# A change to a kernel

A Trainium2 kernel in raw Bass. Each change is traced through the code before it is run; then its result is given, and at the end why.

## The inputs

From the reference program:

~~~python
kernel_name = 'mk_adj_preln_d2_adj_r2_d45499'
_drawn_inputs = setup_inputs
def setup_inputs(seed: int=0):
    np.random.seed(seed)
    _w = jnp.asarray
    def _rec_inputs():
        import jax
        import jax.numpy as jnp
        _gk = jax.random.key(seed)
        x = -8.776e-05 + 1 * jax.random.normal(jax.random.fold_in(_gk, 1), (10000, 128), jnp.float32)
        _a = jax.random.bernoulli(jax.random.fold_in(_gk, 2), 0.0016, (10000, 10000))
        _a = jnp.logical_or(_a, jnp.eye(10000, dtype=bool))
        _af = _a.astype(jnp.float32)
        _af = _af * jax.random.uniform(jax.random.fold_in(_gk, 3), (10000, 10000), jnp.float32, 0.05, 1)
        adj = _af
        return (x, adj)
    x, adj = _rec_inputs()
    def _L0_gnn_setup():
        import jax, jax.numpy as jnp
        import numpy as np
        N_USER = 10000
        N_ITEM = 10000
        HID = 128
        key = jax.random.key(seed)
        k1, k2, k3, k4, k5, k6, k7 = jax.random.split(key, 7)
        scale = 1.0 / np.sqrt(HID)
        return {'user_feat': jax.random.normal(k1, (N_USER, HID), dtype=jnp.float32), 'item_feat': jax.random.normal(k2, (N_ITEM, HID), dtype=jnp.float32), 'adj': jax.random.uniform(k3, (N_USER, N_ITEM), dtype=jnp.float32), 'W_item': jax.random.uniform(k4, (HID, HID), dtype=jnp.float32, minval=-scale, maxval=scale), 'b_item': jax.random.uniform(k5, (HID,), dtype=jnp.float32, minval=-scale, maxval=scale), 'W_user': jax.random.uniform(k6, (HID, HID), dtype=jnp.float32, minval=-scale, maxval=scale), 'b_user': jax.random.uniform(k7, (HID,), dtype=jnp.float32, minval=-scale, maxval=scale)}
    _L0_gnn_all = _L0_gnn_setup()
    _L0_gnn_in = {k: v for k, v in _L0_gnn_all.items() if k in ('item_feat', 'W_item', 'b_item', 'W_user', 'b_user')}
    del _L0_gnn_all
    def _L1_gnn_setup():
        import jax, jax.numpy as jnp
        import numpy as np
        key = jax.random.key(seed)
        k1, k2, k3, k4 = jax.random.split(key, 4)
        N, F_in, F_out = (4096, 128, 128)
        x = jax.random.normal(k1, (N, F_in), dtype=jnp.float32)
        adj = jax.random.uniform(k2, (N, N), dtype=jnp.float32)
        lim = 1.0 / np.sqrt(F_in)
        W = jax.random.uniform(k3, (F_out, F_in), dtype=jnp.float32, minval=-lim, maxval=lim)
        b = jax.random.uniform(k4, (F_out,), dtype=jnp.float32, minval=-lim, maxval=lim)
        return {'x': x, 'adj': adj, 'W': W, 'b': b}
    _L1_gnn_all = _L1_gnn_setup()
    _L1_gnn_in = {k: v for k, v in _L1_gnn_all.items() if k in ('W', 'b')}
    del _L1_gnn_all
    return {'x': x, 'adj': adj, 'L0_gnn_item_feat': _L0_gnn_in['item_feat'], 'L0_gnn_W_item': _L0_gnn_in['W_item'], 'L0_gnn_b_item': _L0_gnn_in['b_item'], 'L0_gnn_W_user': _L0_gnn_in['W_user'], 'L0_gnn_b_user': _L0_gnn_in['b_user'], 'L1_gnn_W': _L1_gnn_in['W'], 'L1_gnn_b': _L1_gnn_in['b']}
def setup_inputs(seed=0):
    import zlib
    import numpy as np
    out = dict(_drawn_inputs(seed))
    spreads = {}
    factors = {}
    for name, (base, spread) in spreads.items():
        noise = np.random.default_rng([zlib.crc32(name.encode()), seed]).standard_normal(out[name].shape)
        drawn = base * np.exp(spread * noise) if base else spread * noise
        out[name] = jnp.asarray(drawn.astype(out[name].dtype))
    for name, factor in factors.items():
        out[name] = (out[name] * factor).astype(out[name].dtype)
    return out
~~~

## The kernel

This version passes the check below. Parts that the changes do not touch are left out, as marked.

~~~python
import concourse.bass as bass
from concourse import mybir
from contextlib import ExitStack
F32 = mybir.dt.float32
F32R = mybir.dt.float32r
ALU = mybir.AluOpType
ACT = mybir.ActivationFunctionType
N = 10000
F = 128
ROWS = 125
CHUNKS = 4
BLOCK = ROWS * CHUNKS
BLOCKS = N // BLOCK
GROUP = CHUNKS * BLOCK
SECTION = 4
SECTIONS = BLOCKS // SECTION
SLOTS = 4
PER_SLOT = BLOCKS // SLOTS
SPLITS = [8, 8, 12, 12, 12]
PARTED = max(SPLITS)
LATER = range(min(SPLITS), PARTED)
WHOLE = BLOCKS - PARTED
SCRATCH = 4096
HALF = GROUP // 2
RING = 4
LN_EPS = 1e-5
def done(n):
    return n + 1
def stored(n):
    return 16 * (n + 1)
def loaded(n):
    return 16 * n
def wait_alone(eng, semaphore, value, passed):
    eng.wait_ge(semaphore, value)
    eng.sem_inc(passed, 1)
def is_split(g, section):
    return g < SPLITS[section]
def halves_until(b, section):
    return 2 * (SECTION * sum(SPLITS[:section]) + SPLITS[section] * (b - SECTION * section))
def natives_until(b, section):
    return (SECTION * (BLOCKS * section - sum(SPLITS[:section]))
            + (BLOCKS - SPLITS[section]) * (b - SECTION * section))
def tensor_lead(g, section):
    layers = 2 if g < SECTION * section else 1
    return layers * (3 if is_split(g, section) else 4) * CHUNKS - (20 if is_split(g, section) else 12)
def column_blocks(section):
    known = SECTION * section
    last = [known - 1] if section else []
    natives = [g for g in range(known, BLOCKS) if not is_split(g, section)]
    out = natives[:2]
    left = [g for g in range(BLOCKS) if g not in out + last]
    n, lead = len(left), 0
    share = sum(tensor_lead(g, section) for g in left) / n
    for i in range(n):
        best = min(left, key=lambda g: (abs(lead + tensor_lead(g, section) - share * (i + 1)), g))
        left.remove(best)
        lead += tensor_lead(best, section)
        out.append(best)
    return out + last
def second_split(v, g):
    return v > 0
def second_blocks(v):
    return list(range(BLOCKS - SECTION * (v + 1), BLOCKS))
def splits_in(v):
    return sum(second_split(v, g) for g in second_blocks(v))
def halves_before(t, v):
    return (halves_until(BLOCKS, SECTIONS - 1)
            + 2 * (SECTION * sum(splits_in(u) for u in range(v)) + splits_in(v) * (t - SECTION * v)))
def natives_before(t, v):
    natives = [SECTION * (u + 1) - splits_in(u) for u in range(v + 1)]
    return natives_until(BLOCKS, SECTIONS - 1) + SECTION * sum(natives[:v]) + natives[v] * (t - SECTION * v)
def loads_before(section_index):
    return PER_SLOT * BLOCKS + SECTION * section_index * (section_index + 1) // 2
def gnn_two_layers(nc, x, adj_t, item_t, w_item_t, b_item4, w_user_t, b_user, w_out_t, b_out4, out):
    ctx = ExitStack()
    with ctx:
        def sb(name, shape, dt=F32):
            return ctx.enter_context(nc.sbuf_tensor(name, shape, dt))
        def bank(name):
            return ctx.enter_context(nc.psum_tensor(name, [128, 512], F32))
        def sem(name):
            return ctx.enter_context(nc.semaphore(name))
        x1_dram = nc.dram_tensor("x1_dram", (BLOCKS, ROWS, CHUNKS * F), F32, kind="Internal").ap()
        part_dram = nc.dram_tensor("part_dram", (BLOCKS, F, BLOCK), F32, kind="Internal").ap()
        h_high = sb("h_high", [ROWS, PARTED * CHUNKS * F], F32R)
        h_low = sb("h_low", [ROWS, PARTED * CHUNKS * F], F32R)
        h_whole = sb("h_whole", [ROWS, WHOLE * CHUNKS * F])
        s_high = sb("s_high", [ROWS, PARTED * CHUNKS * F], F32R)
        s_low = sb("s_low", [ROWS, PARTED * CHUNKS * F], F32R)
        s_whole = sb("s_whole", [ROWS, WHOLE * CHUNKS * F])
        adj_high = [sb(f"adj_high{i}", [ROWS, HALF], F32R) for i in range(RING)]
        adj_low = [sb(f"adj_low{i}", [ROWS, HALF], F32R) for i in range(RING)]
        d_sb = sb("d_sb", [ROWS, BLOCKS * CHUNKS])
        adj_sb = [sb(f"adj{i}", [128, GROUP]) for i in range(SLOTS)]
        acc = sb("acc", [128, GROUP])
        fold = sb("fold", [128, BLOCK])
        ident = sb("ident", [128, 128])
        ones_col = sb("ones_col", [128, 1])
        minus_half = sb("minus_half", [ROWS, CHUNKS])
        wu = sb("wu", [F, F])
        wo = sb("wo", [F, F])
        bu = sb("bu", [F, 1])
        bo_all = sb("bo_all", [ROWS, CHUNKS * F])
        x_in = sb("x_in", [ROWS, CHUNKS, F])
        normed = sb("normed", [ROWS, CHUNKS, F])
        x1 = sb("x1", [ROWS, CHUNKS, F])
        turned = sb("turned", [F, BLOCK])
        r_t = sb("r_t", [F, BLOCK])
        part = sb("part", [F, BLOCK])
        w_item = fold[:, 0:F]
        ones_row = fold[0:1, F:2 * F]
        items = [adj_sb[2], adj_sb[3], acc, adj_sb[2], adj_sb[3]]
        bi_all = x1[:, :, :].rearrange("p c f -> p (c f)")
        h_tmp = [normed[:, :, :].rearrange("p c f -> p (c f)"), x_in[:, :, :].rearrange("p c f -> p (c f)")]
        b_item_row, b_out_row = h_tmp[0][0:1, :], h_tmp[1][0:1, :]
        stats = {k: sb(f"stats_{k}", [ROWS, CHUNKS, 6]) for k in "u2"}
# ... lines 117 to 120 left out
        deg0 = sb("deg0", [ROWS, CHUNKS])
        deg1 = sb("deg1", [ROWS, CHUNKS])
        dpow = sb("dpow", [ROWS, CHUNKS])
        dcur = sb("dcur", [ROWS, CHUNKS])
        z1, z2, ps_u, ps_r, ps_h, ps_s, ps_d = (bank(n) for n in ("z1", "z2", "ps_u", "ps_r", "ps_h", "ps_s", "ps_d"))
        z_banks = [z1, z2]
        consts_in = sem("consts_in")
        consts_set = sem("consts_set")
        w_item_in = sem("w_item_in")
        bias_rows_in = sem("bias_rows_in")
        ident_zero = sem("ident_zero")
        item_in = [sem(f"item_in{i}") for i in range(len(items))]
        bias_mm = sem("bias_mm")
        bias_done = sem("bias_done")
        h_mm = sem("h_mm")
        h_done = sem("h_done")
        adj_in = [sem(f"adj_in{i}") for i in range(SLOTS)]
        highs_made = sem("highs_made")
        lows_made = sem("lows_made")
        halves_used = sem("halves_used")
        natives_used = sem("natives_used")
        row_sums = sem("row_sums")
        waits_passed = sem("waits_passed")
        STAGES = ("u_stats", "u_aggr", "u_var", "u_rstd", "u_shift", "u_norm", "u_turned", "u_relu", "u_added",
                  "z1_summed", "r_relu", "r_turned", "x1_made", "l2_stats", "l2_aggr", "l2_var", "l2_rstd", "l2_shift",
                  "h2_norm", "h2_turned", "h2_relu", "sup_mm", "sup_bias", "s_scaled", "s_high", "s_made",
                  "fold_half", "fold_made", "deg_mm", "deg_zero", "deg_safe", "deg_pow", "d_cur", "d_made",
                  "part_made", "zt_made", "zt_turned", "out_made")
        STAGES_DMA = ("xu_in", "xr_in", "x1_stored", "part_stored", "part_in", "x1_in", "out_stored")
        S = {n: sem(n) for n in STAGES + STAGES_DMA}
        part_zero = sem("part_zero")
        h_sum = sem("h_sum")
        h_high_made = sem("h_high_made")
        held_high = sem("held_high")
        held_low = sem("held_low")
        block = ctx.enter_context(nc.Block())
        def first_pass(eng, body):
            cuts = sorted({0, 1, PARTED, PARTED + 1} | {SECTION * q for q in range(1, SECTIONS + 1)})
            for lo, hi in zip(cuts[:-1], cuts[1:]):
                if hi - lo == 1:
                    body(lo, lo // SECTION, lo == 0)
                else:
                    with eng.Fori(lo, hi) as b:
                        body(b, lo // SECTION, False)
        def before_is_parted(b, section):
            return b <= PARTED if isinstance(b, int) else section < PARTED // SECTION
        def later_whole(g):
            return WHOLE - len(LATER) + g - LATER[0]
        def second_pass(eng, body):
            for t in range(SECTION):
                body(t, 0, t == 0, t % 2)
            for v in range(1, SECTIONS):
                with eng.Fori(SECTION * v, SECTION * (v + 1) - 1, 2) as t:
                    body(t, v, False, 0)
                    body(t + 1, v, False, 1)
        def whole_block(features, i):
            return features[:, i * CHUNKS * F:(i + 1) * CHUNKS * F]
        def h_of(i):
            return whole_block(s_whole, later_whole(i)) if i in LATER else h_tmp[i % 2]
        def second_loads(t, v, p):
            return loads_before(v) + (v + 1) * (t - SECTION * v) + p // SLOTS
        @block.sync
        def _(sp):
            sp.dma_start(w_item, w_item_t).then_inc(w_item_in, 16)
            for i in range(3):
                sp.dma_start(items[i][:, :], item_t[i]).then_inc(item_in[i], 16)
            for dst, src in ((b_item_row, b_item4), (b_out_row, b_out4)):
                sp.dma_start(dst, src).then_inc(bias_rows_in, 16)
            for dst, src in ((wu[:, :], w_user_t), (wo[:, :], w_out_t), (bu[:, :], b_user)):
                sp.dma_start(dst, src).then_inc(consts_in, 16)
            held_back = []
            def natives_up_to(section, p):
                return sum(not is_split(g, section) for g in column_blocks(section)[:p + 1])
            def pass1(b, section, first):
                for p, g in enumerate(column_blocks(section)):
                    if not (first and p < SLOTS):
                        wait_alone(sp, row_sums, BLOCKS * b + p - SLOTS + 1, waits_passed)
                        if p >= SLOTS:
                            natives = natives_until(b, section) + natives_up_to(section, p - SLOTS)
                        else:
                            natives = natives_until(b, section) - min(
                                BLOCKS - SPLITS[q] - natives_up_to(q, BLOCKS - SLOTS + p)
                                for q in (max(section - 1, 0), section))
                        if not first or natives > 0:
                            wait_alone(sp, natives_used, natives, waits_passed)
                    if first and p in (2, 3):
                        sp.wait_ge(h_mm, SLOTS * (p - 1))
                        sp.dma_start(items[p + 1][:, :], item_t[p + 1]).then_inc(item_in[p + 1], 16)
                        held_back.append((p, g))
                        if p == 3:
                            for q, h in held_back:
                                sp.wait_ge(h_mm, SLOTS * (q + 2))
                                sp.dma_start(adj_sb[q][:, :], adj_t[b, h]).then_inc(adj_in[q], 16)
                        continue
                    sp.dma_start(adj_sb[p % SLOTS][:, :], adj_t[b, g]).then_inc(adj_in[p % SLOTS], 16)
# ... lines 216 to 237 left out
        def _(pool):
# ... lines 239 to 247 left out
            pool.wait_ge(consts_set, 4)
            def power(dst, src, wait_on, signal, k):
                pool.wait_ge(S[wait_on], done(k + 1))
                pool.tensor_tensor(dst[:, :], src[:, :], minus_half[:, :], ALU.pow).then_inc(S[signal], 1)
            def load_x(dst, src, signal):
                pool.dma_start(dst[:, :, :].rearrange("p c f -> p (c f)"), src).then_inc(S[signal], 16)
            def end_of_block(e):
                load_x(x_in, x[e], "xr_in")
                power(dpow, deg1, "deg_safe", "deg_pow", e)
                power(rstd["2"], var["2"], "l2_var", "l2_rstd", e)
            def pass1(b, section, first):
                if first:
                    pool.wait_ge(h_high_made, PARTED)
                    pool.wait_ge(h_done, BLOCKS)
                else:
                    wait_alone(pool, S["u_norm"], done(b), waits_passed)
                    wait_alone(pool, S["x1_made"], done(b - 1), waits_passed)
                load_x(x_in, x[b], "xu_in")
                power(rstd["u"], var["u"], "u_var", "u_rstd", b)
                if not first:
                    wait_alone(pool, S["u_norm"], done(b + 1), waits_passed)
                    end_of_block(b - 1)
            def pass2(t, v, first, half):
                if first:
                    wait_alone(pool, S["x1_made"], done(BLOCKS - 1), waits_passed)
                    end_of_block(BLOCKS - 1)
                    pool.wait_ge(S["x1_stored"], stored(BLOCKS))
                    pool.wait_ge(S["part_stored"], loaded(BLOCKS))
                wait_alone(pool, S["zt_made"], done(t), waits_passed)
                pool.dma_start(part[:, :], part_dram[BLOCKS - 1 - t]).then_inc(S["part_in"], 16)
                wait_alone(pool, S["out_made"], done(t), waits_passed)
                load_x(x1, x1_dram[BLOCKS - 1 - t], "x1_in")
            first_pass(pool, pass1)
            second_pass(pool, pass2)
        @block.scalar
        def _(act):
            for name in ("u_relu", "r_relu", "h2_relu", "part_made", "u_norm", "h2_norm", "s_scaled", "s_high"):
                act.sem_inc(S[name], 1)
            for name in ("x1_stored", "out_stored"):
                act.sem_inc(S[name], 16)
            act.wait_ge(part_zero, 1)
            for b in range(SECTION):
                act.dma_start(part_dram[b], part[:, :]).then_inc(S["part_stored"], 16)
            act.wait_ge(consts_in, 48)
            for i in range(PARTED):
                act.wait_ge(h_sum, i + 1)
                act.activation(whole_block(h_high, i), h_of(i), ACT.Copy).then_inc(h_high_made, 1)
            def apply_norm(src, key, prefix, k, signal):
                act.wait_ge(S[prefix + "_shift"], done(k + 1))
                for c in range(CHUNKS):
# ... lines 298 to 300 left out
            def scale_s(e, split):
                act.wait_ge(S["sup_bias"], done(e + 1))
                for c in range(CHUNKS):
                    last = act.activation(normed[:, c, :], normed[:, c, :], ACT.Copy, scale=dcur[:, c:c + 1])
                last.then_inc(S["s_scaled"], 1)
                act.wait_ge(S["s_scaled"], done(e + 1))
                to = s_high[:, bass.ts(e, CHUNKS * F)] if split else s_whole[:, bass.ts(e - PARTED, CHUNKS * F)]
                act.activation(to, normed[:, :, :].rearrange("p c f -> p (c f)"), ACT.Copy).then_inc(S["s_high"], 1)
            def round_half(m, ring, p, half):
                if not isinstance(m, int) or m >= RING:
                    act.wait_ge(halves_used, m - RING + 1)
                act.activation(adj_high[ring % RING][:, :], adj_sb[p % SLOTS][0:ROWS, half * HALF:(half + 1) * HALF],
                               ACT.Copy).then_inc(highs_made, 1)
            def store_x1(e):
                act.wait_ge(S["s_made"], done(e + 1))
                act.dma_start(x1_dram[e], x1[:, :, :].rearrange("p c f -> p (c f)")).then_inc(S["x1_stored"], 16)
            def relu_h2(e):
                act.wait_ge(S["h2_turned"], done(e + 1))
                act.activation(turned[:, :], ps_h[:, 0:BLOCK], ACT.Relu).then_inc(S["h2_relu"], 1)
            def pass1(b, section, first):
                n = 0
                for p, g in enumerate(column_blocks(section)):
                    if p == 4:
                        if not first:
                            act.wait_ge(S["s_made"], done(b - 1))
                        apply_norm(x_in, "u", "u", b, "u_norm")
                    if p == 8:
                        act.wait_ge(S["u_turned"], done(b + 1))
                        if not first:
                            act.wait_ge(S["sup_mm"], done(b - 1))
                        act.activation(turned[:, :], ps_u[:, 0:BLOCK], ACT.Relu).then_inc(S["u_relu"], 1)
                    if p == 10 and not first:
                        apply_norm(x1, "2", "l2", b - 1, "h2_norm")
                    if p == 13 and not first:
                        act.wait_ge(S["u_added"], done(b + 1))
                        relu_h2(b - 1)
                    if p == 17 and not first:
                        scale_s(b - 1, before_is_parted(b, section))
                    if p == BLOCKS - 1 and not first:
                        store_x1(b - 1)
                    if is_split(g, section):
                        act.wait_ge(adj_in[p % SLOTS], 16 * (PER_SLOT * b + p // SLOTS + 1))
                        for half in range(2):
                            round_half(halves_until(b, section) + n, n, p, half)
                            n += 1
                if section:
                    act.wait_ge(S["z1_summed"], done(b - SECTION + 1))
                else:
                    act.wait_ge(halves_used, halves_until(b + 1, section))
                    act.wait_ge(natives_used, natives_until(b + 1, section))
                act.wait_ge(S["r_turned"], done(b))
                act.activation(r_t[:, :], z1[:, 0:BLOCK], ACT.Relu, bias=bu[:, 0:1]).then_inc(S["r_relu"], 1)
                if section:
                    act.wait_ge(halves_used, halves_until(b + 1, section))
                    act.wait_ge(natives_used, natives_until(b + 1, section))
                    act.wait_ge(S["part_stored"], loaded(b))
                    act.activation(part[:, :], z2[:, 0:BLOCK], ACT.Copy).then_inc(S["part_made"], 1)
                    act.wait_ge(S["part_made"], done(b - SECTION + 1))
                    act.dma_start(part_dram[b], part[:, :]).then_inc(S["part_stored"], 16)
            def store_out(t):
                act.wait_ge(S["out_made"], done(t + 1))
                act.dma_start(out[BLOCKS - 1 - t], normed[:, :, :].rearrange("p c f -> p (c f)")).then_inc(
                    S["out_stored"], 16)
            def pass2(t, v, first, half):
                if first:
# ... lines 366 to 368 left out
                    store_x1(BLOCKS - 1)
                    act.wait_ge(halves_used, halves_until(BLOCKS, SECTIONS - 1))
                    for g in range(WHOLE):
                        act.activation(whole_block(h_high, g), whole_block(s_whole, g), ACT.Copy).then_inc(held_high, 1)
                n = 0
                for p, g in enumerate(second_blocks(v)):
                    if p == min(9, SECTION * (v + 1) - 1) and not first:
                        store_out(t - 1)
                    if second_split(v, g):
                        act.wait_ge(adj_in[p % SLOTS], 16 * (second_loads(t, v, p) + 1))
                        for h in range(2):
                            round_half(halves_before(t, v) + n, n, p, h)
                            n += 1
# ... lines 382 to 386 left out
        def _(dve):
# ... lines 388 to 391 left out
            dve.memset(part[:, :], 0.0).then_inc(part_zero, 1)
            dve.wait_ge(bias_mm, 2)
            dve.tensor_copy(bi_all, ps_u[0:ROWS, :]).then_inc(bias_done, 1)
            dve.tensor_copy(bo_all[:, :], ps_h[0:ROWS, :]).then_inc(bias_done, 1)
            dve.wait_ge(bias_done, 2)
            for i in range(BLOCKS):
                ps = (ps_s, ps_r)[i % 2]
                dve.wait_ge(h_mm, i + 1)
                if i < PARTED:
                    dve.tensor_tensor(h_of(i), ps[0:ROWS, :], bi_all, ALU.add).then_inc(h_sum, 1)
                    dve.wait_ge(h_high_made, i + 1)
                    dve.tensor_tensor(whole_block(h_low, i), h_of(i), whole_block(h_high, i).bitcast(F32),
                                      ALU.subtract).then_inc(h_done, 1)
                else:
                    dve.tensor_tensor(whole_block(h_whole, i - PARTED), ps[0:ROWS, :], bi_all, ALU.add).then_inc(
                        h_done, 1)
            def ln_stats(src, key, n):
                for c in range(CHUNKS):
                    last = dve.bn_stats(stats[key][:, c, :], src[:, c, :])
                return last
            def ln_start(src, key, prefix, k):
                ln_stats(src, key, k).then_inc(S[prefix + "_stats"], 1)
                wait_alone(dve, S[prefix + "_stats"], done(k + 1), waits_passed)
                for c in range(CHUNKS):
                    last = dve.bn_aggr(mv[key][:, c, :], stats[key][:, c, :])
# ... lines 417 to 444 left out
            def support_bias(e):
                dve.wait_ge(S["sup_mm"], done(e + 1))
                dve.tensor_tensor(normed[:, :, :].rearrange("p c f -> p (c f)"), ps_s[0:ROWS, :], bo_all[:, :],
                                  ALU.add).then_inc(S["sup_bias"], 1)
            def second_features(e, split):
                if split:
                    at = bass.ts(e, CHUNKS * F)
                    wait_alone(dve, S["s_high"], done(e + 1), waits_passed)
                    dve.tensor_tensor(s_low[:, at], normed[:, :, :].rearrange("p c f -> p (c f)"),
                                      s_high[:, at].bitcast(F32), ALU.subtract)
                dve.wait_ge(S["s_scaled"], done(e + 1))
                dve.wait_ge(S["s_high"], done(e + 1))
                for c in range(CHUNKS):
                    last = dve.scalar_tensor_tensor(out=x1[:, c, :], in0=normed[:, c, :], scalar=dcur[:, c:c + 1],
                                                    in1=x1[:, c, :], op0=ALU.mult, op1=ALU.add)
                last.then_inc(S["s_made"], 1)
            def take_low(m, ring, p, half):
                if not isinstance(m, int) or m >= RING:
                    dve.wait_ge(halves_used, m - RING + 1)
                dve.wait_ge(highs_made, m + 1)
                dve.tensor_tensor(adj_low[ring % RING][:, :], adj_sb[p % SLOTS][0:ROWS, half * HALF:(half + 1) * HALF],
                                  adj_high[ring % RING][:, :].bitcast(F32), ALU.subtract).then_inc(lows_made, 1)
            def pass1(b, section, first):
                n = 0
                for p, g in enumerate(column_blocks(section)):
                    if p == 2:
                        dve.wait_ge(S["xu_in"], loaded(b + 1))
                        ln_start(x_in, "u", "u", b)
                    if p == 3:
                        ln_shift("u", "u", b)
                    if not first:
                        if p == 5:
                            degrees(b - 1)
                        if p == 7:
                            first_residual(b - 1)
                        if p == 8:
                            scales(b - 1)
                        if p == 9:
                            ln_shift("2", "l2", b - 1)
                        if p == 16:
                            support_bias(b - 1)
                        if p == 18:
                            second_features(b - 1, before_is_parted(b, section))
                    if is_split(g, section):
                        for half in range(2):
                            take_low(halves_until(b, section) + n, n, p, half)
                            n += 1
                    dve.wait_ge(adj_in[p % SLOTS], 16 * (PER_SLOT * b + p // SLOTS + 1))
                    if p == 1:
                        if not first:
                            dve.wait_ge(S["fold_made"], done(b))
                        dve.tensor_tensor(acc[0:ROWS, :], adj_sb[0][0:ROWS, :], adj_sb[1][0:ROWS, :], ALU.add).then_inc(
                            row_sums, 2)
                    if p > 1:
                        dve.wait_ge(row_sums, BLOCKS * b + p)
                        dve.tensor_tensor(acc[0:ROWS, :], acc[0:ROWS, :], adj_sb[p % SLOTS][0:ROWS, :], ALU.add).then_inc(
                            row_sums, 1)
                dve.wait_ge(row_sums, BLOCKS * (b + 1))
                dve.tensor_tensor(acc[0:ROWS, 0:HALF], acc[0:ROWS, 0:HALF], acc[0:ROWS, HALF:], ALU.add).then_inc(S["fold_half"], 1)
                dve.wait_ge(S["fold_half"], done(b + 1))
                dve.wait_ge(S["deg_mm"], done(b))
                dve.tensor_tensor(fold[0:ROWS, :], acc[0:ROWS, 0:BLOCK], acc[0:ROWS, BLOCK:HALF], ALU.add).then_inc(
                    S["fold_made"], 1)
            def take_sum(t, v, half):
                dve.wait_ge(halves_used, halves_before(t, v))
                dve.wait_ge(natives_used, natives_before(t, v))
                dve.wait_ge(S["part_in"], loaded(t))
                dve.wait_ge(S["zt_turned"], done(t - 1))
                dve.tensor_tensor(r_t[:, :], z_banks[half][:, 0:BLOCK], part[:, :], ALU.add).then_inc(
                    S["zt_made"], 1)
            def finish(t):
                dve.wait_ge(S["out_stored"], stored(t))
                wait_alone(dve, S["zt_turned"], done(t + 1), waits_passed)
                dve.tensor_copy(dcur[:, :], d_sb[:, bass.ts(BLOCKS - 1 - t, CHUNKS)]).then_inc(S["d_cur"], 1)
                dve.wait_ge(S["d_cur"], done(BLOCKS + t + 1))
                dve.wait_ge(S["x1_in"], loaded(t + 1))
                for c in range(CHUNKS):
                    last = dve.scalar_tensor_tensor(out=normed[:, c, :], in0=ps_r[0:ROWS, c * F:(c + 1) * F],
                                                    scalar=dcur[:, c:c + 1], in1=x1[:, c, :], op0=ALU.mult,
                                                    op1=ALU.add)
                last.then_inc(S["out_made"], 1)
            def pass2(t, v, first, half):
                if first:
# ... lines 528 to 533 left out
                    for g in range(WHOLE):
                        dve.wait_ge(held_high, g + 1)
                        dve.tensor_tensor(whole_block(h_low, g), whole_block(s_whole, g),
                                          whole_block(h_high, g).bitcast(F32), ALU.subtract).then_inc(held_low, 1)
                n = 0
                for p, g in enumerate(second_blocks(v)):
                    if p == 2 and not first:
                        take_sum(t, v, 1 - half)
                    if p == min(7, SECTION * (v + 1) - 1) and not first:
                        finish(t - 1)
                    if second_split(v, g):
                        for h in range(2):
                            take_low(halves_before(t, v) + n, n, p, h)
                            n += 1
            first_pass(dve, pass1)
# ... lines 549 to 552 left out
        def _(pe):
            for name in ("u_turned", "u_added", "z1_summed", "r_turned", "h2_turned", "sup_mm", "deg_mm",
                         "zt_turned"):
                pe.sem_inc(S[name], 1)
            pe.wait_ge(bias_rows_in, 32)
            pe.wait_ge(w_item_in, 16)
            pe.wait_ge(consts_set, 4)
            for ps, row in ((ps_u, b_item_row), (ps_h, b_out_row)):
                pe.matmul(ps[0:ROWS, :], ones_row[:, 0:ROWS], row, start=True, stop=True).then_inc(bias_mm, 1)
            for i in range(BLOCKS):
                ps = (ps_s, ps_r)[i % 2]
                if i % CHUNKS == 0:
                    pe.wait_ge(item_in[i // CHUNKS], 16)
                if i >= 2:
                    pe.wait_ge(h_done, i - 1)
                for c in range(CHUNKS):
                    at = (i % CHUNKS * CHUNKS + c) * ROWS
                    last = pe.matmul(ps[0:ROWS, c * F:(c + 1) * F], items[i // CHUNKS][:, at:at + ROWS], w_item,
                                     start=True, stop=True)
                last.then_inc(h_mm, 1)
            pe.wait_ge(consts_in, 48)
            pe.wait_ge(h_done, BLOCKS)
            def tile(features, i, c):
                at = (i * CHUNKS + c) * F
                return features[:, at:at + F]
            def native_products(z, features, i, p, starts, ends):
                for c in range(CHUNKS):
                    last = pe.matmul(z[:, 0:BLOCK], tile(features, i, c),
                                     adj_sb[p % SLOTS][0:ROWS, c * BLOCK:(c + 1) * BLOCK],
                                     start=starts and c == 0, stop=ends and c == CHUNKS - 1)
                return last
            def split_products(z, high, low, i, ring, half, starts, ends):
                a_high, a_low = adj_high[ring % RING], adj_low[ring % RING]
                for j in range(CHUNKS // 2):
                    c = half * CHUNKS // 2 + j
                    at = slice(j * BLOCK, (j + 1) * BLOCK)
                    pe.matmul(z[:, 0:BLOCK], tile(high, i, c), a_high[:, at], start=starts and c == 0, stop=False)
                    pe.matmul(z[:, 0:BLOCK], tile(low, i, c), a_high[:, at], start=False, stop=False)
                    last = pe.matmul(z[:, 0:BLOCK], tile(high, i, c), a_low[:, at], start=False,
                                     stop=ends and c == CHUNKS - 1)
                return last
            def turn_rows(ps, src, signal):
                for c in range(CHUNKS):
                    last = pe.transpose(ps[:, c * ROWS:(c + 1) * ROWS], src[:, c, :], ident[0:ROWS, 0:ROWS])
                last.then_inc(S[signal], 1)
# ... lines 598 to 608 left out
            def turn_r(e):
                pe.wait_ge(S["r_relu"], done(e + 1))
                pe.wait_ge(S["x1_made"], done(e))
                turn_back(ps_r, r_t, "r_turned")
            def turn_h2(e):
                pe.wait_ge(S["h2_norm"], done(e + 1))
                pe.wait_ge(S["h2_relu"], done(e))
                turn_rows(ps_h, normed, "h2_turned")
            def support(e):
                pe.wait_ge(S["h2_relu"], done(e + 1))
                pe.wait_ge(S["sup_bias"], done(e))
                for c in range(CHUNKS):
                    last = pe.matmul(ps_s[0:ROWS, c * F:(c + 1) * F], turned[:, c * ROWS:(c + 1) * ROWS], wo[:, :],
                                     start=True, stop=True)
                last.then_inc(S["sup_mm"], 1)
            def pass1(b, section, first):
                order = column_blocks(section)
                known = SECTION * section
                both = [p for p, g in enumerate(order) if g < known]
                n = 0
                if not first:
                    pe.wait_ge(S["r_relu"], done(b))
                for p, g in enumerate(order):
                    ends = p == BLOCKS - 1
                    pe.wait_ge(adj_in[p % SLOTS], 16 * (PER_SLOT * b + p // SLOTS + 1))
                    if p in both[:1]:
                        pe.wait_ge(S["part_made"], done(b - SECTION))
                        pe.wait_ge(S["s_made"], done(known - 1))
                    if ends and section:
                        pe.wait_ge(S["s_made"], done(known))
                    if is_split(g, section):
                        for half in range(2):
                            pe.wait_ge(lows_made, halves_until(b, section) + n + 1)
                            last = split_products(z1, h_high, h_low, g, n, half, p == 0, ends)
                            if ends and half and section:
                                last.then_inc(S["z1_summed"], 1)
                            if g < known:
                                last = split_products(z2, s_high, s_low, g, n, half, p == both[0], ends)
                            last.then_inc(halves_used, 1)
                            n += 1
                    else:
                        h, i = (s_whole, later_whole(g)) if g in LATER else (h_whole, g - PARTED)
                        last = native_products(z1, h, i, p, p == 0, ends)
                        if ends and section:
                            last.then_inc(S["z1_summed"], 1)
                        if g < known:
                            last = native_products(z2, s_whole, g - PARTED, p, p == both[0], ends)
                        last.then_inc(natives_used, 1)
                    if p == 5:
                        pe.wait_ge(S["u_norm"], done(b + 1))
                        pe.wait_ge(S["u_relu"], done(b))
                        turn_rows(ps_u, normed, "u_turned")
                    if p == 9:
                        pe.wait_ge(S["u_relu"], done(b + 1))
                        pe.matmul(z1[:, 0:BLOCK], wu[:, :], turned[:, :], start=False, stop=False).then_inc(
                            S["u_added"], 1)
                    if not first:
                        if p == 1:
                            degree_sums(b - 1)
                        if p == 4:
                            turn_r(b - 1)
                        if p == 10:
                            turn_h2(b - 1)
                        if p == 14:
                            support(b - 1)
            def pass2(t, v, first, half):
# ... lines 675 to 685 left out
                for p, g in enumerate(order):
# ... lines 687 to 691 left out
                    if second_split(v, g):
                        high, low, i = (s_high, s_low, g) if g < PARTED else (h_high, h_low, g - PARTED)
                        for h in range(2):
                            pe.wait_ge(lows_made, halves_before(t, v) + n + 1)
                            split_products(z, high, low, i, n, h, starts, ends).then_inc(halves_used, 1)
                            n += 1
                    else:
                        native_products(z, s_whole, g - PARTED, p, starts, ends).then_inc(natives_used, 1)
                    if first and p == 0:
                        turn_r(BLOCKS - 1)
                    if first and p == 1:
                        turn_h2(BLOCKS - 1)
                    if not first and p == 3:
                        turn_sum(t - 1)
            def turn_sum(t):
                pe.wait_ge(S["zt_made"], done(t + 1))
                pe.wait_ge(S["out_made"], done(t))
                turn_back(ps_r, r_t, "zt_turned")
            first_pass(pe, pass1)
            second_pass(pe, pass2)
            turn_sum(BLOCKS - 1)
def build(nc, shapes):
    def dram(name, shape, kind="ExternalInput"):
        return nc.dram_tensor(name, shape, F32, kind=kind).ap()
# ... lines 716 to 718 left out
def kernel(x, adj, L0_gnn_item_feat, L0_gnn_W_item, L0_gnn_b_item, L0_gnn_W_user, L0_gnn_b_user, L1_gnn_W, L1_gnn_b):
# ... lines 720 to 722 left out
    def by_chunks(a):
        return np.ascontiguousarray(a.reshape(BLOCKS, CHUNKS, ROWS, F).transpose(0, 2, 1, 3)).reshape(
            BLOCKS, ROWS, CHUNKS * F)
# ... lines 726 to 728 left out
    arrays = {
# ... lines 730 to 734 left out
        "in_b_item": np.tile(np.asarray(L0_gnn_b_item), CHUNKS).reshape(1, CHUNKS * F),
# ... lines 736 to 738 left out
        "in_b_out": np.tile(np.asarray(L1_gnn_b), CHUNKS).reshape(1, CHUNKS * F),
# ... lines 740 to 746 left out
~~~

## The check

Each version is built for the chip and then run in the instruction-level simulator with its race detector on. The run must end, and the outputs must be finite and agree with the reference within bounds. A version can fail by a data race, a semaphore race, a deadlock, NaN or inf, wrong values, a read of memory that it has not written, or a refusal by the build. The simulator fills memory that was never written with NaN and refuses most reads of bytes that still belong to an earlier tile.

## Change 1, to the kernel above

~~~diff
--- before.py
+++ after.py
@@ -16,11 +16,12 @@
 SECTIONS = BLOCKS // SECTION
 SLOTS = 4
 PER_SLOT = BLOCKS // SLOTS
-SPLITS = [8, 8, 12, 12, 12]
-PARTED = max(SPLITS)
-LATER = range(min(SPLITS), PARTED)
+PARTED = 12
+FRESH = [(), (), (), (12, 13, 14, 16), (12, 13, 14, 16)]
+SPLITS = [held + len(fresh) for held, fresh in zip([8, 8, PARTED, PARTED, PARTED], FRESH)]
+LATER = range(SPLITS[0], PARTED)
 WHOLE = BLOCKS - PARTED
-SCRATCH = 4096
+SCRATCH = 1024
 HALF = GROUP // 2
 RING = 4
 LN_EPS = 1e-5
@@ -34,7 +35,10 @@
     eng.wait_ge(semaphore, value)
     eng.sem_inc(passed, 1)
 def is_split(g, section):
-    return g < SPLITS[section]
+    return g < SPLITS[section] - len(FRESH[section]) or g in FRESH[section]
+def fresh_before(b, section):
+    per_block = [sum(2 if g < SECTION * q else 1 for g in fresh) for q, fresh in enumerate(FRESH)]
+    return SECTION * sum(per_block[:section]) + per_block[section] * (b - SECTION * section)
 def halves_until(b, section):
     return 2 * (SECTION * sum(SPLITS[:section]) + SPLITS[section] * (b - SECTION * section))
 def natives_until(b, section):
@@ -52,7 +56,9 @@
     n, lead = len(left), 0
     share = sum(tensor_lead(g, section) for g in left) / n
     for i in range(n):
-        best = min(left, key=lambda g: (abs(lead + tensor_lead(g, section) - share * (i + 1)), g))
+        turn = (i + 2) * len(FRESH[section]) // n > sum(g in FRESH[section] for g in out)
+        choice = [g for g in left if (g in FRESH[section]) == turn]
+        best = min(choice or left, key=lambda g: (abs(lead + tensor_lead(g, section) - share * (i + 1)), g))
         left.remove(best)
         lead += tensor_lead(best, section)
         out.append(best)
@@ -93,7 +99,8 @@
         d_sb = sb("d_sb", [ROWS, BLOCKS * CHUNKS])
         adj_sb = [sb(f"adj{i}", [128, GROUP]) for i in range(SLOTS)]
         acc = sb("acc", [128, GROUP])
-        fold = sb("fold", [128, BLOCK])
+        fresh_high = [sb(f"fresh_high{i}", [ROWS, CHUNKS * F], F32R) for i in range(2)]
+        fresh_low = [sb(f"fresh_low{i}", [ROWS, CHUNKS * F], F32R) for i in range(2)]
         ident = sb("ident", [128, 128])
         ones_col = sb("ones_col", [128, 1])
         minus_half = sb("minus_half", [ROWS, CHUNKS])
@@ -107,6 +114,7 @@
         turned = sb("turned", [F, BLOCK])
         r_t = sb("r_t", [F, BLOCK])
         part = sb("part", [F, BLOCK])
+        fold = turned
         w_item = fold[:, 0:F]
         ones_row = fold[0:1, F:2 * F]
         items = [adj_sb[2], adj_sb[3], acc, adj_sb[2], adj_sb[3]]
@@ -124,6 +132,7 @@
         dcur = sb("dcur", [ROWS, CHUNKS])
         z1, z2, ps_u, ps_r, ps_h, ps_s, ps_d = (bank(n) for n in ("z1", "z2", "ps_u", "ps_r", "ps_h", "ps_s", "ps_d"))
         z_banks = [z1, z2]
+        h_banks = [ps_s, ps_r, z1, z2]
         consts_in = sem("consts_in")
         consts_set = sem("consts_set")
         w_item_in = sem("w_item_in")
@@ -133,10 +142,11 @@
         bias_mm = sem("bias_mm")
         bias_done = sem("bias_done")
         h_mm = sem("h_mm")
-        h_done = sem("h_done")
         adj_in = [sem(f"adj_in{i}") for i in range(SLOTS)]
         highs_made = sem("highs_made")
         lows_made = sem("lows_made")
+        fresh_highs = sem("fresh_highs")
+        fresh_lows = sem("fresh_lows")
         halves_used = sem("halves_used")
         natives_used = sem("natives_used")
         row_sums = sem("row_sums")
@@ -151,6 +161,7 @@
         part_zero = sem("part_zero")
         h_sum = sem("h_sum")
         h_high_made = sem("h_high_made")
+        h_low_made = sem("h_low_made")
         held_high = sem("held_high")
         held_low = sem("held_low")
         block = ctx.enter_context(nc.Block())
@@ -164,6 +175,10 @@
                         body(b, lo // SECTION, False)
         def before_is_parted(b, section):
             return b <= PARTED if isinstance(b, int) else section < PARTED // SECTION
+        def fresh_features(g, section):
+            if g not in FRESH[section]:
+                return []
+            return [(0, h_whole, g - PARTED)] + ([(1, s_whole, g - PARTED)] if g < SECTION * section else [])
         def later_whole(g):
             return WHOLE - len(LATER) + g - LATER[0]
         def second_pass(eng, body):
@@ -184,8 +199,6 @@
             sp.dma_start(w_item, w_item_t).then_inc(w_item_in, 16)
             for i in range(3):
                 sp.dma_start(items[i][:, :], item_t[i]).then_inc(item_in[i], 16)
-            for dst, src in ((b_item_row, b_item4), (b_out_row, b_out4)):
-                sp.dma_start(dst, src).then_inc(bias_rows_in, 16)
             for dst, src in ((wu[:, :], w_user_t), (wo[:, :], w_out_t), (bu[:, :], b_user)):
                 sp.dma_start(dst, src).then_inc(consts_in, 16)
             held_back = []
@@ -258,7 +271,7 @@
             def pass1(b, section, first):
                 if first:
                     pool.wait_ge(h_high_made, PARTED)
-                    pool.wait_ge(h_done, BLOCKS)
+                    pool.wait_ge(h_low_made, PARTED)
                 else:
                     wait_alone(pool, S["u_norm"], done(b), waits_passed)
                     wait_alone(pool, S["x1_made"], done(b - 1), waits_passed)
@@ -285,6 +298,8 @@
                 act.sem_inc(S[name], 1)
             for name in ("x1_stored", "out_stored"):
                 act.sem_inc(S[name], 16)
+            for dst, src in ((b_item_row, b_item4), (b_out_row, b_out4)):
+                act.dma_start(dst, src).then_inc(bias_rows_in, 16)
             act.wait_ge(part_zero, 1)
             for b in range(SECTION):
                 act.dma_start(part_dram[b], part[:, :]).then_inc(S["part_stored"], 16)
@@ -319,6 +334,7 @@
                 act.activation(turned[:, :], ps_h[:, 0:BLOCK], ACT.Relu).then_inc(S["h2_relu"], 1)
             def pass1(b, section, first):
                 n = 0
+                fresh_used = 0
                 for p, g in enumerate(column_blocks(section)):
                     if p == 4:
                         if not first:
@@ -338,7 +354,13 @@
                         scale_s(b - 1, before_is_parted(b, section))
                     if p == BLOCKS - 1 and not first:
                         store_x1(b - 1)
+                    for layer, features, i in fresh_features(g, section):
+                        act.wait_ge(halves_used, halves_until(b, section) + fresh_used)
+                        act.activation(fresh_high[layer][:, :], whole_block(features, i), ACT.Copy).then_inc(
+                            fresh_highs, 1)
                     if is_split(g, section):
+                        if g in FRESH[section]:
+                            fresh_used = n + 2
                         act.wait_ge(adj_in[p % SLOTS], 16 * (PER_SLOT * b + p // SLOTS + 1))
                         for half in range(2):
                             round_half(halves_until(b, section) + n, n, p, half)
@@ -372,7 +394,7 @@
                         act.activation(whole_block(h_high, g), whole_block(s_whole, g), ACT.Copy).then_inc(held_high, 1)
                 n = 0
                 for p, g in enumerate(second_blocks(v)):
-                    if p == min(9, SECTION * (v + 1) - 1) and not first:
+                    if p == (9 if v > 1 else 7 if v else 3) and not first:
                         store_out(t - 1)
                     if second_split(v, g):
                         act.wait_ge(adj_in[p % SLOTS], 16 * (second_loads(t, v, p) + 1))
@@ -395,16 +417,16 @@
             dve.tensor_copy(bo_all[:, :], ps_h[0:ROWS, :]).then_inc(bias_done, 1)
             dve.wait_ge(bias_done, 2)
             for i in range(BLOCKS):
-                ps = (ps_s, ps_r)[i % 2]
+                to = h_of(i) if i < PARTED else whole_block(h_whole, i - PARTED)
+                if 2 <= i < PARTED:
+                    dve.wait_ge(h_low_made, i - 1)
                 dve.wait_ge(h_mm, i + 1)
-                if i < PARTED:
-                    dve.tensor_tensor(h_of(i), ps[0:ROWS, :], bi_all, ALU.add).then_inc(h_sum, 1)
-                    dve.wait_ge(h_high_made, i + 1)
-                    dve.tensor_tensor(whole_block(h_low, i), h_of(i), whole_block(h_high, i).bitcast(F32),
-                                      ALU.subtract).then_inc(h_done, 1)
-                else:
-                    dve.tensor_tensor(whole_block(h_whole, i - PARTED), ps[0:ROWS, :], bi_all, ALU.add).then_inc(
-                        h_done, 1)
+                dve.tensor_tensor(to, h_banks[i % 4][0:ROWS, :], bi_all, ALU.add).then_inc(h_sum, 1)
+                j = i - 1
+                if 0 <= j < PARTED:
+                    dve.wait_ge(h_high_made, j + 1)
+                    dve.tensor_tensor(whole_block(h_low, j), h_of(j), whole_block(h_high, j).bitcast(F32),
+                                      ALU.subtract).then_inc(h_low_made, 1)
             def ln_stats(src, key, n):
                 for c in range(CHUNKS):
                     last = dve.bn_stats(stats[key][:, c, :], src[:, c, :])
@@ -466,6 +488,7 @@
                                   adj_high[ring % RING][:, :].bitcast(F32), ALU.subtract).then_inc(lows_made, 1)
             def pass1(b, section, first):
                 n = 0
+                fresh = 0
                 for p, g in enumerate(column_blocks(section)):
                     if p == 2:
                         dve.wait_ge(S["xu_in"], loaded(b + 1))
@@ -485,6 +508,11 @@
                             support_bias(b - 1)
                         if p == 18:
                             second_features(b - 1, before_is_parted(b, section))
+                    for layer, features, i in fresh_features(g, section):
+                        fresh += 1
+                        wait_alone(dve, fresh_highs, fresh_before(b, section) + fresh, waits_passed)
+                        dve.tensor_tensor(fresh_low[layer][:, :], whole_block(features, i),
+                                          fresh_high[layer][:, :].bitcast(F32), ALU.subtract).then_inc(fresh_lows, 1)
                     if is_split(g, section):
                         for half in range(2):
                             take_low(halves_until(b, section) + n, n, p, half)
@@ -502,7 +530,8 @@
                 dve.wait_ge(row_sums, BLOCKS * (b + 1))
                 dve.tensor_tensor(acc[0:ROWS, 0:HALF], acc[0:ROWS, 0:HALF], acc[0:ROWS, HALF:], ALU.add).then_inc(S["fold_half"], 1)
                 dve.wait_ge(S["fold_half"], done(b + 1))
-                dve.wait_ge(S["deg_mm"], done(b))
+                dve.wait_ge(S["u_added"], done(b + 1))
+                dve.wait_ge(S["sup_mm"], done(b))
                 dve.tensor_tensor(fold[0:ROWS, :], acc[0:ROWS, 0:BLOCK], acc[0:ROWS, BLOCK:HALF], ALU.add).then_inc(
                     S["fold_made"], 1)
             def take_sum(t, v, half):
@@ -537,9 +566,9 @@
                                           whole_block(h_high, g).bitcast(F32), ALU.subtract).then_inc(held_low, 1)
                 n = 0
                 for p, g in enumerate(second_blocks(v)):
-                    if p == 2 and not first:
+                    if p == (2 if v else 0) and not first:
                         take_sum(t, v, 1 - half)
-                    if p == min(7, SECTION * (v + 1) - 1) and not first:
+                    if p == (7 if v else 1) and not first:
                         finish(t - 1)
                     if second_split(v, g):
                         for h in range(2):
@@ -560,18 +589,19 @@
             for ps, row in ((ps_u, b_item_row), (ps_h, b_out_row)):
                 pe.matmul(ps[0:ROWS, :], ones_row[:, 0:ROWS], row, start=True, stop=True).then_inc(bias_mm, 1)
             for i in range(BLOCKS):
-                ps = (ps_s, ps_r)[i % 2]
+                ps = h_banks[i % 4]
                 if i % CHUNKS == 0:
                     pe.wait_ge(item_in[i // CHUNKS], 16)
-                if i >= 2:
-                    pe.wait_ge(h_done, i - 1)
+                if i >= 4:
+                    pe.wait_ge(h_sum, i - 3)
                 for c in range(CHUNKS):
                     at = (i % CHUNKS * CHUNKS + c) * ROWS
                     last = pe.matmul(ps[0:ROWS, c * F:(c + 1) * F], items[i // CHUNKS][:, at:at + ROWS], w_item,
                                      start=True, stop=True)
                 last.then_inc(h_mm, 1)
             pe.wait_ge(consts_in, 48)
-            pe.wait_ge(h_done, BLOCKS)
+            pe.wait_ge(h_low_made, PARTED)
+            pe.wait_ge(h_sum, BLOCKS)
             def tile(features, i, c):
                 at = (i * CHUNKS + c) * F
                 return features[:, at:at + F]
@@ -626,6 +656,7 @@
                 known = SECTION * section
                 both = [p for p, g in enumerate(order) if g < known]
                 n = 0
+                fresh = 0
                 if not first:
                     pe.wait_ge(S["r_relu"], done(b))
                 for p, g in enumerate(order):
@@ -637,13 +668,19 @@
                     if ends and section:
                         pe.wait_ge(S["s_made"], done(known))
                     if is_split(g, section):
+                        by_layer = [(h_high, h_low, g), (s_high, s_low, g)]
+                        for layer, _, _ in fresh_features(g, section):
+                            by_layer[layer] = (fresh_high[layer], fresh_low[layer], 0)
+                            fresh += 1
+                        if g in FRESH[section]:
+                            wait_alone(pe, fresh_lows, fresh_before(b, section) + fresh, waits_passed)
                         for half in range(2):
                             pe.wait_ge(lows_made, halves_until(b, section) + n + 1)
-                            last = split_products(z1, h_high, h_low, g, n, half, p == 0, ends)
+                            last = split_products(z1, *by_layer[0], n, half, p == 0, ends)
                             if ends and half and section:
                                 last.then_inc(S["z1_summed"], 1)
                             if g < known:
-                                last = split_products(z2, s_high, s_low, g, n, half, p == both[0], ends)
+                                last = split_products(z2, *by_layer[1], n, half, p == both[0], ends)
                             last.then_inc(halves_used, 1)
                             n += 1
                     else:
@@ -701,7 +738,7 @@
                         turn_r(BLOCKS - 1)
                     if first and p == 1:
                         turn_h2(BLOCKS - 1)
-                    if not first and p == 3:
+                    if not first and p == min(3, SECTION * (v + 1) - 3):
                         turn_sum(t - 1)
             def turn_sum(t):
                 pe.wait_ge(S["zt_made"], done(t + 1))
~~~

### Trace

1. The hunks in order:
 - Constants: `PARTED = 12`, `FRESH`, `SPLITS` = [8, 8, 12, 16, 16], `LATER` = 8..11, `SCRATCH` 4096 to 1024.
 - `is_split`, `fresh_before` and the order made by `column_blocks`.
 - Buffers: `fold` becomes `turned`; two `fresh_high` and two `fresh_low` are added. `h_banks` = ps_s, ps_r, z1, z2.
 - Semaphores: `h_done` goes; `fresh_highs`, `fresh_lows` and `h_low_made` come.
 - Bias row DMAs move from sync to scalar; pool waits on `h_low_made`.
 - Scalar: fresh copies and the `store_out` position. Vector: pipelined h loop, fresh lows, new waits before `fold`, positions of `take_sum` and `finish`.
 - Tensor: four h banks, fresh operands, position of `turn_sum`.

2. Space, bytes per partition. h/s split features: 4 × 24576 = 98304. Whole features: 2 × 16384 = 32768. Rings: 8 × 4000 = 32000. Adjacency slots: 32000. `acc`: 8000. `d_sb`: 320. Fresh: 4 × 2048 = 8192. Running total 211584. `ident`, `wu`, `wo`: 1536. `bo_all`, `x_in`, `normed`, `x1`: 8192. `turned`, `r_t`, `part`: 6000. `ones_col`, `minus_half`, `bu`: 24. That gives 227336, plus 192 for stats and 64 for deg0, deg1, dpow and dcur: 227592. Lines 117 to 120 hide a few [125, 4]-sized tensors of perhaps 200 bytes. The Trainium skill's SBUF page gives 224 KiB = 229376; less 1024 of scratch leaves 228352. About 500 bytes remain before padding; 32-byte padding of the odd sizes costs roughly 300. It fits narrowly, provided `SCRATCH` is what the unprinted lines reserve.

3. Is 1024 bytes of scratch enough for pool DMAs? These are 125 rows of 2048 bytes or 128 of 2000, a few in flight. The printed lines give no demand above it; the builder's use is unseen.

4. `h` loop on the vector engine. i=0: waits `h_mm` 1, writes h_tmp[0], `h_sum` 1. i=1: writes h_tmp[1], then j=0 waits `h_high_made` 1 and makes low 0. i=2: waits `h_low_made` 1 before overwriting h_tmp[0]; low 0 was issued at i=1, and its reader on scalar finished before `h_high_made` 1. i=8..11 write s_whole 4..7. i=12 writes h_whole 0 and makes low 11, so `h_low_made` reaches 12. Every wait has an earlier increment.

5. Are h banks overwritten too soon? PE at i=4 waits `h_sum` 1, the read of bank 0; at i=19 it waits 16, the read for i=15. Before pass 1 it waits `h_sum` 20, so z1 and z2 are drained; `bias_mm` used ps_u and ps_h. Each group of column slices starts and stops within itself. Closed.

6. `x_in` doubles as h_tmp[1]. Pool now waits `h_high_made` 12 and `h_low_made` 12; sums from i=12 on touch h_whole only. Bias rows land in `normed` and `x_in` by scalar DMAs with `bias_rows_in` 32 in all; PE waits 32 and vector waits `bias_mm` 2 before writing those bytes. `acc` as items[2] is read up to i=11, and vector writes it after `h_mm` 20. Fine.

7. `fold = turned`. `w_item` and `ones_row` lie in it; the first other writer is `u_relu` of block 0, which waits `u_turned`, issued on PE after all h products. In block b, vector writes `fold` after `u_added` done(b+1) = b+2, which is the initial 1 plus b+1 additions, and after `sup_mm` done(b) = b+1, which is 1 plus supports 0..b-1. These close both PE readers of `turned` and, through them, both scalar writers. The removed `deg_mm` wait: `degree_sums(b-1)` is at PE p=1, before `support(b-1)` at p=14, and the skill's tensor-engine page says MATMULs complete in program order. In block b+1, scalar rewrites `turned` at p=8 after `u_turned`, from PE p=5, after `degree_sums(b)` at p=1. After block 19, `relu_h2` follows `turn_h2(19)` at p=1; the call of `degree_sums(19)` is unprinted.

8. Does the new fold wait hang? Vector reaches it after row sum 20; PE's p=9 and p=14 need only earlier steps of scalar and vector. No cycle.

9. Order in section 3: known = 12, last [11], natives 15, 17, 18, 19, out [15, 17], n = 17. `(i + 2) * 4 // 17` reaches 1, 2, 3, 4 at i = 3, 7, 11, 15, so fresh blocks sit at p = 5, 9, 13, 17. Section 4: out [17, 18], last [15], the same positions. Sections 0 to 2 have `turn` false and keep their order. All 20 blocks appear once.

10. Counts. Section 3: four layer-0 copies per block, so 4. Section 4: 12, 13, 14 have two layers and 16 has one, so 7. `fresh_before(16, 4)` = 16 and `fresh_before(17, 4)` = 23. `fresh` on vector and PE rises to 4 or 7, matching scalar's increments. Halves per block are 32 in sections 3 and 4, a multiple of RING; natives are 4. `natives_until` and the pass-2 offsets derive from `SPLITS`, so they follow.

11. Is a fresh buffer overwritten while read? At p=9 of block 12, scalar waits `halves_until + fresh_used`, where `fresh_used` is n+2 set at p=5: both halves there, z2 products included where there are any, because `halves_used` is raised on the last one. For the first fresh block it waits for all earlier blocks. Vector's write of `fresh_low` follows through `fresh_highs`; PE reads after `fresh_lows`, which covers both tensors.

12. Do the sources exist? h_whole 0..2 and 4 were written before `h_sum` 20, which PE waited on; scalar and vector meet PE later through `halves_used`. s_whole 0..2 in block 16: e=14 is written in block 15 at p=17; `store_x1(14)` at p=19 waits `s_made` done(15), after vector's `s_high` wait. Block 15's s_whole 3 is read natively at p=19 after `s_made` done(16). Operands are fp32 inputs with float32r outputs, as in the held copies.

13. Deadlock among fresh waits: scalar at p=13 needs PE past product 9, which needs scalar steps through p=9 (`u_norm` at 4, `u_relu` at 8 is needed only after product 9). At p=17 scalar first does `scale_s`, needing vector's p=16 and PE's p=14; vector then waits at its own p=17. PE's p=10 and p=14 steps need scalar steps at 10 and 13. Always earlier positions; the chain ends. Loads: sync waits on row sums and natives of already loaded blocks.

14. Pass 2, v=0, t=1: vector `take_sum` at p=0 waits block 0's natives, PE `turn_sum(0)` at p=1 waits `zt_made` 2's count, vector `finish(0)` at p=1 waits `zt_turned`, scalar stores at p=3. r_t was last read by `turn_r(19)` in t=0, before those natives end; the other z bank is being filled. v=1: 2, 7, 3 and 7 as before; v>1 is unchanged. No circular wait.

15. Weighing: no certain fault appears. The riskiest new access is the `fold` write into `turned`, closed by `dve.wait_ge(S["sup_mm"], done(b))` with `u_added`; next is the fresh rewrite, closed by `halves_until(b, section) + fresh_used`. The remaining doubt is the tight SBUF total and the smaller scratch, reserved in unprinted lines. The forecast is that the version passes.

Verdict before the run: it passes the check (chance of passing: 82 in 100).

### Result

The version passed the check.

## Why change 1 passed

A near version failed with a data race:

~~~text
RaceCondition: Single-core race (core 0)
WRITE(normed) without proper synchronization with prior op READ(normed) which is DVE instruction #6, but this WRITE is only synchronized with DVE instructions through #4.
Prior Instruction I-5859 : DVE TensorTensor wait:S[h_high_made]>=1 out=[dt.float32r@h_low_set:[[6144, 125], [1, 512]]] in=[dt.float32@normed_set:[[512, 125], [1, 512]], dt.float32@h_high_set:[[6144, 125], [1, 512]]] op=AluOpType.subtract  update:S[h_low_made]++1
[cut]
~~~

From that version to this one (the hunks that bear on the fault; 14 others are left out):

~~~diff
--- before.py
+++ after.py
@@ -398,4 +419,6 @@
             for i in range(BLOCKS):
                 to = h_of(i) if i < PARTED else whole_block(h_whole, i - PARTED)
+                if 2 <= i < PARTED:
+                    dve.wait_ge(h_low_made, i - 1)
                 dve.wait_ge(h_mm, i + 1)
                 dve.tensor_tensor(to, h_banks[i % 4][0:ROWS, :], bi_all, ALU.add).then_inc(h_sum, 1)
~~~

The easiest place to break is the reuse of `h_tmp`, which is `normed` and `x_in`. In the kernel before the change, `pe.wait_ge(h_done, i - 1)` let product i start only after subtract i-2, so vector's `dve.wait_ge(h_mm, i + 1)` also carried that order. With four `h_banks`, tensor instead waits `pe.wait_ge(h_sum, i - 3)`, and only from i = 4, so `h_mm` says nothing about the subtract.

The loop now issues sum 0, sum 1, low 0, sum 2. Sum 2 overwrites `normed`, which low 0 reads. `dve.wait_ge(h_low_made, i - 1)` requires 1 at i = 2, exactly low 0. From i = 8 the sums go to `s_whole`, then `h_whole`.

In the printed hunk of this loop, the near version lacks only that wait. Its message names low 0 as the prior read (`S[h_high_made]>=1`, out `h_low`, in `normed`) and a write to `normed` synchronized only through #4, short of #6; the cut writer is likely sum 2. The deciding rule behind the message: a write on the vector engine needs a wait or an explicit drain that proves the earlier read complete, even though both are on one engine.

Other reuses are closed too: `fold` by the `u_added` and `sup_mm` waits, and fresh buffers by `halves_until(b, section) + fresh_used`.

The trace in hindsight. The forecast was right. Step 4 decided it: it found that i=2 "waits `h_low_made` 1 before overwriting h_tmp[0]", the order the near version lacked. The recounts agree: 227592 bytes, fresh positions 5, 9, 13 and 17, 4 and 7 fresh copies per block, and `h_low_made` reaching 12. Steps 2 and 3 rested on left-out lines: the scratch reservation and the small tensors. Step 7 left the call of `degree_sums(19)` unseen. The pass settles that the allocation fits and that 1024 bytes of scratch satisfies this check; a chip was not run.

To carry over. When a loop is pipelined over more PSUM banks and a semaphore is split, check which SBUF reuses the old wait also ordered through another engine, and find a printed wait that covers each one now.
